# A change to a kernel

A Trainium2 kernel in raw Bass. Each change is traced through the code before it is run; then its result is given, and at the end why.

## The kernel

This version passes the check below. Parts that the changes do not touch are left out, as marked.

~~~python
from contextlib import ExitStack, contextmanager
import concourse.bass as bass
import numpy as np
from concourse import mybir
F32 = mybir.dt.float32
F32R = mybir.dt.float32r
BF16 = mybir.dt.bfloat16
I32 = mybir.dt.int32
I16 = mybir.dt.int16
ALU = mybir.AluOpType
ACT = mybir.ActivationFunctionType
AX_X = mybir.AxisListType.X
P = 128
N = 512
D = 768
KC = D // P
NT = N // P
# ... lines 18 to 20 left out
HD = D // HEADS
ORF = 384
GAT = 8
C1 = D // GAT
C2 = C1 + 2
NCLS = 6
# ... lines 27 to 46 left out
V_GATE, V_ROUTE, V_BAL, NVEC = 0, 8, 12, 24
TURNS = dict(mix0=3 + 1 + 8, gnn0=16, ffn0=7, mix1=4, gnn1=2, ffn1=4, gnn2=1, mix2=4, ffn2=24, mix3=4, gnn3=1, mlp3=8, ffn3=6)
WHOLE = ("ffn1", "ffn3")
class Side:
    def __init__(self, eng, name, own, events):
        self.eng, self.name, self.own, self.events = eng, name, own, events
        self.seen, self.i, self.per, self.pending = {}, None, {}, {}
    def due(self, sem, k=1):
        n = self.seen[sem.name] = self.seen.get(sem.name, 0) + k
        return n if self.i is None else self.i * self.per.get(sem.name, 0) + n
# ... lines 57 to 59 left out
    def step(self, ins):
        ins.then_inc(self.own, 1)
        self.eng.wait_ge(self.own, self.due(self.own))
# ... lines 63 to 66 left out
        before, held = dict(self.seen), dict(self.pending)
# ... lines 68 to 78 left out
LOOP_EVENTS = {
    "edges/pe": {"dve_to_pe": 2},
# ... lines 81 to 105 stand in the diff
        "bank_free_by_act0": 1, "bank_free_by_act1": 1, "bank_free_by_act2": 1},
    "experts0/act": {"dve_to_act": 6, "tile_for_act": 6, "bank_free_by_act0": 1, "bank_free_by_act1": 1,
        "bank_free_by_act2": 1, "bank_free_by_act3": 1, "bank_free_by_act4": 1, "bank_free_by_act5": 1},
    "experts0/dve": {"tile_for_dve": 18, "bank_free_by_dve0": 2, "bank_free_by_dve1": 2, "bank_free_by_dve2": 2,
        "bank_free_by_dve3": 2, "bank_free_by_dve4": 2, "bank_free_by_dve5": 2, "act_to_dve": 6,
        "bank_free_by_dve6": 6},
# ... lines 112 to 117 left out
    "attention1/act": {"dve_to_act": 6, "tile_for_act": 2, "bank_free_by_act3": 1, "bank_free_by_act0": 1},
    "gat1/act": {"tile_for_act": 4, "bank_free_by_act2": 1, "bank_free_by_act3": 1, "bank_free_by_act4": 1,
        "bank_free_by_act5": 1},
    "attention1/dve": {"dve_own": 2, "tile_for_dve": 10, "bank_free_by_dve0": 1, "bank_free_by_dve1": 2,
        "bank_free_by_dve2": 1, "bank_free_by_dve3": 1, "bank_free_by_dve4": 2, "bank_free_by_dve5": 1,
        "act_to_dve": 8, "bank_free_by_dve6": 1, "bank_free_by_dve7": 1},
    "gat1/dve": {"dve_own": 22, "tile_for_dve": 4, "bank_free_by_dve0": 1, "bank_free_by_dve1": 1, "act_to_dve": 8,
        "bank_free_by_dve6": 1, "bank_free_by_dve7": 1},
# ... lines 126 to 136 left out
    "attention2/act": {"dve_to_act": 6, "tile_for_act": 2, "bank_free_by_act3": 1, "bank_free_by_act0": 1},
    "experts2/act": {"dve_to_act": 6, "tile_for_act": 6, "bank_free_by_act3": 1, "bank_free_by_act4": 1,
        "bank_free_by_act5": 1, "bank_free_by_act0": 1, "bank_free_by_act1": 1, "bank_free_by_act2": 1},
    "attention3/act": {"dve_to_act": 6, "tile_for_act": 2, "bank_free_by_act3": 1, "bank_free_by_act0": 1},
    "mlp3/act": {"tile_for_act": 6, "act_own": 6},
    "attention2/dve": {"dve_own": 2, "tile_for_dve": 10, "bank_free_by_dve0": 1, "bank_free_by_dve1": 2,
        "bank_free_by_dve2": 1, "bank_free_by_dve3": 1, "bank_free_by_dve4": 2, "bank_free_by_dve5": 1,
        "act_to_dve": 8, "bank_free_by_dve6": 1, "bank_free_by_dve7": 1},
    "experts2/dve": {"tile_for_dve": 13, "bank_free_by_dve0": 2, "bank_free_by_dve1": 2, "bank_free_by_dve2": 2,
        "bank_free_by_dve3": 2, "bank_free_by_dve4": 2, "bank_free_by_dve5": 2, "act_to_dve": 6,
        "bank_free_by_dve6": 1},
    "attention3/dve": {"dve_own": 2, "tile_for_dve": 10, "bank_free_by_dve0": 1, "bank_free_by_dve1": 2,
        "bank_free_by_dve2": 1, "bank_free_by_dve3": 1, "bank_free_by_dve4": 2, "bank_free_by_dve5": 1,
        "act_to_dve": 8, "bank_free_by_dve6": 1, "bank_free_by_dve7": 1},
    "mlp3/dve": {"tile_for_dve": 6, "bank_free_by_dve0": 1, "bank_free_by_dve1": 1, "bank_free_by_dve2": 1,
        "bank_free_by_dve3": 1, "bank_free_by_dve4": 1, "bank_free_by_dve5": 1, "act_to_dve": 6},
}
def build(nc, t, out, only=None, LOOP_EVENTS={}):
    parts = [p for p in TURNS if only is None or p in only]
# ... lines 156 to 163 left out
    with ctx:
        def sb(name, shape, dt=F32, where=ctx):
            return where.enter_context(nc.sbuf_tensor(name, shape, dt))
        def sem(name):
            return ctx.enter_context(nc.semaphore(name))
        raw = sb("raw", [P, 2, 3, KC, P])
        w_hi = sb("w_hi", [P, 2, 3, KC, P], F32R)
        w_lo = sb("w_lo", [P, 2, 3, KC, P], F32R)
        x = sb("x", [P, KC, N])
        acc = sb("acc", [P, KC, N])
        scr = sb("scr", [P, KC, N])
        aux = sb("aux", [P, 4, N])
# ... lines 176 to 181 stand in the diff
        small = sb("small", [P, KC, NSMALL])
        small_hi = sb("small_hi", [P, KC, NSMALL], F32R)
        small_lo = sb("small_lo", [P, KC, NSMALL], F32R)
        vecs = sb("vecs", [P, NVEC])
        counts = sb("counts", [P, NT, N], I16)
        no_edge = sb("no_edge", [P, NT, N], BF16)
        junk = sb("junk", [1, 16])
        ident = sb("ident", [P, P])
        ones = sb("ones", [P, P])
        ones_r = sb("ones_r", [P, P], F32R)
        ones_b = sb("ones_b", [P, 2], BF16)
        nv = sb("nv", [P, 16, NT])
        al = sb("al", [P, 2, NT, GAT])
        with ExitStack() as s:
            e_hi = sb("e_hi", [P, NT, N], F32R, s)
            e_lo = sb("e_lo", [P, NT, N], F32R, s)
# ... lines 198 to 206 left out
        with ExitStack() as s:
            q2 = sb("q2", [P, N], F32, s)
            k2 = sb("k2", [P, N], F32, s)
# ... lines 210 to 215 stand in the diff
            kv = sb("kv", [P, 2, P], F32, s)
# ... lines 217 to 230 left out
                rt = sb("rt", [P, 6, 32], F32, s2)
# ... lines 232 to 237 stand in the diff
        setup_done = sem("setup_done")
        pool_done = sem("pool_done")
        raw_in = [sem(f"raw_in{b}") for b in range(6)]
        w_high, w_split, w_used = sem("w_high"), sem("w_split"), sem("w_used")
        raw_used = sem("raw_used")
        tile_for = {"act": sem("tile_for_act"), "dve": sem("tile_for_dve")}
        bank_free = {r: [sem(f"bank_free_by_{r}{b}") for b in range(8)] for r in ("act", "dve")}
        act_to_dve, act_to_pe = sem("act_to_dve"), sem("act_to_pe")
        dve_to_act, dve_to_pe = sem("dve_to_act"), sem("dve_to_pe")
# ... lines 247 to 252 stand in the diff
        def _(sp):
# ... lines 254 to 270 left out
        def _(pool):
            pool.memset(ident[:, :], 0.0).then_inc(pool_done, 1)
# ... lines 273 to 297 left out
        def _(pe):
            S = Side(pe, "pe", None, LOOP_EVENTS)
            S.pending = {}
            def use(b):
                if S.pending.get(b):
                    reader = S.pending.pop(b)
                    pe.wait_ge(bank_free[reader][b], S.due(bank_free[reader][b]))
            def done(mm, b, reader):
                mm.then_inc(tile_for[reader], 1)
                S.pending[b] = reader
            def blocks(n=1):
                pe.wait_ge(w_split, S.due(w_split, n))
            owed = [0]
            def blocks_used(n=1, last=True):
                if not last:
                    owed[0] += n
                    return
                pe.matmul(ps[0:2, 7, 0:2], ones_b[:, :], ones_b[:, :], start=True, stop=True,
                          skip_group_check=True).then_inc(w_used, n)
            def whole_block(turn, b):
                pe.wait_ge(raw_in[b], turn * 16 + 16)
            def whole_block_used():
                pe.matmul(ps[0:2, 7, 0:2], ones_b[:, :], ones_b[:, :], start=True, stop=True,
                          skip_group_check=True).then_inc(raw_used, 1)
            def first_turn(p):
                return sum(TURNS[q] for q in parts[:parts.index(p)])
            def mm3(o, wh, wl, xh, xl, first, last):
                mm = pe.matmul(o, wh, xh, start=first, stop=False, skip_group_check=True)
                if owed[0]:
                    mm.then_inc(w_used, owed[0])
                    owed[0] = 0
                pe.matmul(o, wh, xl, start=False, stop=False, skip_group_check=True)
                return pe.matmul(o, wl, xh, start=False, stop=last, skip_group_check=True)
            def tile_t(b, g, j, X, reader, chunks=range(KC), c0=0, c1=N, since=None):
                use(b)
                for n, k in enumerate(chunks):
                    if since:
                        pe.wait_ge(dve_to_pe, since[k])
                    mm = mm3(ps[:, b, c0:c1], w_hi[:, g, j, k], w_lo[:, g, j, k], X[0][:, k, c0:c1], X[1][:, k, c0:c1],
                             n == 0, n == len(chunks) - 1)
# ... lines 338 to 344 stand in the diff
                        pe.wait_ge(dve_to_pe, since[2])
                    for j in range(3):
                        use(j)
                    for k in range(KC):
                        pe.wait_ge(dve_to_pe, since[k])
                        for j in range(3):
                            mm = mm3(ps[:, j], w_hi[:, 0, j, k], w_lo[:, 0, j, k], X[0][:, k], X[1][:, k], k == 0, k == KC - 1)
# ... lines 352 to 362 stand in the diff
                    for m in range(NT):
                        use(m)
                    for k in range(KC):
                        pe.wait_ge(dve_to_pe, since[k])
# ... lines 367 to 389 left out
            def graph_t(reader):
                hn = [B[h][:, :, :].rearrange("p k n -> p (k n)").rearrange("p (m d) -> p m d", m=NT) for h in range(2)]
                for j in range(KC):
                    use(j)
                    for m in range(NT):
                        mm = mm3(ps[:, j], hn[0][:, m, j * P:j * P + P], hn[1][:, m, j * P:j * P + P],
                                 e_hi[:, m], e_lo[:, m], m == 0, m == NT - 1)
                    done(mm, j, reader)
# ... lines 398 to 424 left out
            def gat_rows(g):
                if g == 0:
                    bcast(6, "dve")
                else:
                    bcast(2, "act")
                    bcast(3, "act", 1)
            def gat_den():
                use(6)
                for m in range(NT):
                    pe.wait_ge(dve_to_pe, S.due(dve_to_pe))
                    pe.matmul(ps[:, 6], ones_r[:, :], e_hi[:, m], start=m == 0, stop=False, skip_group_check=True)
# ... lines 436 to 441 stand in the diff
                        blocks(2)
                        for m in range(NT):
# ... lines 444 to 448 left out
                            for k in range(KC):
                                if g == m == 0:
                                    pe.wait_ge(dve_to_pe, normed[k])
# ... lines 452 to 527 left out
            def gelu_mlp(X, what):
                with S.loop(what, 4) as i:
                    turn_t(X, "act", normed, last=False)
                    for j in range(KC):
                        S.pending.pop(j)
                    turn_t(H, "dve", chunks_due(), staged=True)
# ... lines 534 to 608 left out
            def unpend():
                for b in list(S.pending):
                    use(b)
            def part(p):
                return p in parts
# ... lines 614 to 617 left out
            pe.wait_ge(loaded, 64)
            norm_twice()
# ... lines 620 to 642 stand in the diff
                graph_t("dve")
            if part("ffn0"):
# ... lines 645 to 831 left out
        def _(act):
# ... lines 833 to 835 left out
            def freed(ins, b):
                ins.then_inc(bank_free["act"][b], 1)
                act.wait_ge(bank_free["act"][b], S.due(bank_free["act"][b]))
            def mark(sem):
                marks[0] = (marks[0] + 1) % 7
                act.activation(junk[:, marks[0]:marks[0] + 1], ones[0:1, 0:1], ACT.Copy).then_inc(sem, 1)
            def load_rows(n):
                if not first_rows[0]:
                    act.wait_ge(rows_free, S.due(rows_free))
                first_rows[0] = False
                n = bass.ds(n, 1)
                act.dma_start(rows[:, :, :], t["rows"][n].rearrange("o a d -> (o a) d").partition_broadcast(P))\
                   .then_inc(rows_in, 16)
            def col(name, n=0):
                c = COL[name] + n
                return cols[:, c:c + 1] if isinstance(c, int) else cols[:, bass.ds(c, 1)]
# ... lines 852 to 908 left out
            def head_output(bias, from_psum=False):
                for s in range(KC + 1):
                    if s < KC:
                        q = 2 * (s % 2)
                        if from_psum:
                            act.wait_ge(tile_for["act"], S.due(tile_for["act"]))
                            src = ps[:, s]
                        else:
                            act.wait_ge(dve_to_act, S.due(dve_to_act))
                            src = scr[:, s]
# ... lines 919 to 924 left out
                            r.then_inc(act_to_dve, 1)
# ... lines 926 to 931 stand in the diff
                       .then_inc(orf_in, 16)
# ... lines 933 to 963 left out
            def gelu_mlp(what, bias, func):
                with S.loop(what, 4) as i:
                    for j in range(KC):
                        act.wait_ge(tile_for["act"], S.due(tile_for["act"]))
                        S.step(act.activation(ps[:, j], ps[:, j], func, bias=col(bias, i * KC + j)))
                        act.copy(H[0][:, j], ps[:, j]).then_inc(act_to_dve, 1)
# ... lines 970 to 978 left out
            def router_exp():
                act.wait_ge(dve_to_act, S.due(dve_to_act))
                act.activation(gate_s[:, 1], gate_s[:, 0], ACT.Exp).then_inc(act_to_dve, 1)
            act.dma_start(src_i[:, :], t["src"]).then_inc(edges_in, 16)
# ... lines 983 to 986 left out
            act.dma_start(vecs[:, :], t["vecs"].partition_broadcast(P)).then_inc(loaded, 16)
            act.wait_ge(loaded, 64)
# ... lines 989 to 1012 stand in the diff
                for m in range(NT):
                    act.copy(bn[:, m], an[:, m]).then_inc(act_to_dve, 1)
                edge_weights()
            if "ffn0" in parts:
                norm(x, acc, A)
                act.wait_ge(dve_to_act, S.due(dve_to_act))
                act.activation(gate_s[:, 2], gate_s[:, 1], ACT.Exp, scale=-1.0).then_inc(act_to_dve, 1)
# ... lines 1020 to 1143 left out
        def _(dve):
# ... lines 1145 to 1148 left out
            def freed(ins, b):
                ins.then_inc(bank_free["dve"][b], 1)
                dve.wait_ge(bank_free["dve"][b], S.due(bank_free["dve"][b]))
            def mark(sem):
                marks[0] = (marks[0] + 1) % 7
                dve.memset(junk[:, 8 + marks[0]:9 + marks[0]], 0.0).then_inc(sem, 1)
            def col(name, n=0):
                c = COL[name] + n
                return cols[:, c:c + 1] if isinstance(c, int) else cols[:, bass.ds(c, 1)]
            def low(X, j, v, beta=None):
                dve.wait_ge(act_to_dve, S.due(act_to_dve))
                if beta:
                    dve.scalar_tensor_tensor(out=X[1][:, j], in0=v, scalar=col(beta, j), in1=X[0][:, j], op0=ALU.add,
                                             op1=ALU.subtract).then_inc(dve_to_pe, 1)
                    return
                dve.tensor_tensor(X[1][:, j], v, X[0][:, j], ALU.subtract).then_inc(dve_to_pe, 1)
# ... lines 1165 to 1222 left out
            def features_n():
                for g in range(2):
                    for m in range(NT):
                        c = slice(384 * g, 384 * g + 384)
                        dve.wait_ge(act_to_dve, S.due(act_to_dve))
                        ins = dve.tensor_tensor(bn[1][:, m, c], sn[:, m, c], bn[0][:, m, c], ALU.subtract)
                return ins
# ... lines 1230 to 1259 left out
            def edge_weights():
                def low_e(m):
                    dve.tensor_tensor(e_lo[:, m], scr[:, m], e_hi[:, m], ALU.subtract).then_inc(dve_to_pe, 1)
                for m in range(NT):
# ... lines 1264 to 1270 left out
                    if m >= 1:
# ... lines 1272 to 1280 stand in the diff
                    if s < KC and not from_psum:
# ... lines 1282 to 1290 left out
                    if s >= 2:
                        j = s - 2
# ... lines 1293 to 1298 stand in the diff
                    c = slice(384 * g, 384 * g + 384)
                    dve.wait_ge(tile_for["dve"], S.due(tile_for["dve"]))
                    freed(dve.tensor_tensor(accn[:, m, c], ps[:, b, 0:384], accn[:, m, c], ALU.add), b)
            def add_t(dst, bias=None):
                for j in range(KC):
                    dve.wait_ge(tile_for["dve"], S.due(tile_for["dve"]))
                    if bias:
                        ins = dve.scalar_tensor_tensor(out=dst[:, j], in0=ps[:, j], scalar=col(bias, j), in1=dst[:, j],
                                                       op0=ALU.add, op1=ALU.add)
                    else:
                        ins = dve.tensor_tensor(dst[:, j], ps[:, j], dst[:, j], ALU.add)
# ... lines 1310 to 1470 left out
            with S.loop("edges", EC // 2) as i:
                for c in range(2):
                    dve.wait_ge(tile_for["dve"], S.due(tile_for["dve"]))
                    for r, f in enumerate((src_f, dst_f)):
                        ins = dve.tensor_scalar(hot[:, c, r], iota[:, :], f[:, bass.ds(i * 2 + c, 1)], None, ALU.is_equal)
                    ins.then_inc(dve_to_pe, 1)
            dve.wait_ge(tile_for["dve"], S.due(tile_for["dve"], 2))
            for m in range(NT):
                dve.tensor_copy(aux[:, m], ps[:, m]).then_inc(bank_free["dve"][m], 1)
                dve.wait_ge(bank_free["dve"][m], S.due(bank_free["dve"][m]))
                dve.tensor_copy(counts[:, m], aux[:, m]).then_inc(dve_to_pe, 1)
# ... lines 1482 to 1488 left out
            if "mix0" in parts:
# ... lines 1490 to 1517 stand in the diff
                    dve.wait_ge(act_to_dve, S.due(act_to_dve))
                    dve.tensor_tensor(bn[1][:, m], accn[:, m], bn[0][:, m], ALU.subtract)
# ... lines 1520 to 1764 left out
def weight_stream(v, parts):
    out = []
    def cols_of(w):
        out.extend(w[:, 384 * g:384 * g + 384] for g in range(w.shape[1] // 384))
# ... lines 1769 to 1783 left out
    if "mix0" in parts:
        w = v["L0_mix_qkv_w"]
        thirds(w[:, 0:D], w[:, D:2 * D], w[:, 2 * D:])
        cols_of(v["L0_mix_proj_w"])
# ... lines 1788 to 1798 stand in the diff
        def packed(j):
# ... lines 1800 to 1815 left out
        cols_of(np.concatenate([padded(w, 256, 1) for w in ups], 1))
# ... lines 1817 to 1857 left out
def lay_out(v, parts):
# ... lines 1859 to 1865 left out
    rows = np.zeros((NROWS, 2, D), np.float32)
    rows[0:8, 0], rows[0:8, 1] = v["L0_gnn_a_src1"], v["L0_gnn_a_dst1"]
    rows[ROW_L0B, 0], rows[ROW_L0B, 1] = v["L0_gnn_a_src2"][0], v["L0_gnn_a_dst2"][0]
    rows[ROW_L1, 0], rows[ROW_L1, 1] = v["L1_gnn_a_src1"].reshape(D), v["L1_gnn_a_dst1"].reshape(D)
    rows[ROW_L1B, 0], rows[ROW_L1B, 1] = v["L1_gnn_a_src2"][0], v["L1_gnn_a_dst2"][0]
    rows[ROW_KV0] = v["L0_mix_qkv_b"].reshape(3, D)[1:]
    rows[ROW_KV2, 0], rows[ROW_KV2, 1] = v["L2_mix_bk"], v["L2_mix_bv"]
    rows[ROW_KV3] = v["L3_mix_qkv_b"].reshape(3, D)[1:]
# ... lines 1874 to 1877 left out
    made = {
        "x": t_layout(v["x"].T),
# ... lines 1880 to 1885 stand in the diff
        "vecs": vecs,
        "orf": v["L0_mix_w_orf"].reshape(3, 4, HD, ORF).transpose(0, 2, 1, 3).reshape(3, HD, 4 * ORF),
# ... lines 1888 to 1895 left out
def kernel(**inputs):
# ... lines 1897 to 1903 stand in the diff
    build(nc, t, out, list(TURNS), LOOP_EVENTS)
    r = run_bass_kernel_spmd(nc, [{k + "_dram": a for k, a in arrays.items()}], core_ids=[0])
    return r.results[0]["out_dram"].transpose(1, 0, 2).reshape(D, N).T
~~~

## The check

Each version is built for the chip and then run in the instruction-level simulator with its race detector on. The run must end, and the outputs must be finite and agree with the reference within bounds. A version can fail by a data race, a semaphore race, a deadlock, NaN or inf, wrong values, a read of memory that it has not written, or a refusal by the build. The simulator fills memory that was never written with NaN and refuses most reads of bytes that still belong to an earlier tile.

## Change 1, to the kernel above

~~~diff
--- before.py
+++ after.py
@@ -81,25 +81,11 @@
     "performer/pe": {"dve_to_pe": 4, "act_to_pe": 4, "bank_free_by_dve7": 4, "w_split": 6, "bank_free_by_dve0": 4,
         "bank_free_by_dve1": 4, "bank_free_by_dve2": 2, "bank_free_by_act3": 8, "bank_free_by_act4": 8,
         "bank_free_by_act5": 8, "bank_free_by_act6": 4},
-    "mlp0/pe": {"dve_to_pe": 6, "bank_free_by_dve4": 1, "bank_free_by_dve5": 1, "bank_free_by_dve0": 1, "bank_free_by_dve1": 1, "bank_free_by_dve2": 1, "bank_free_by_dve3": 1, "w_split": 12},
     "performer/act": {"dve_to_act": 4, "tile_for_act": 28, "orf_in": 16, "bank_free_by_act3": 8,
         "bank_free_by_act4": 8, "bank_free_by_act5": 8, "bank_free_by_act6": 4},
-    "mlp0/act": {"tile_for_act": 6, "act_own": 6},
     "edges/dve": {"tile_for_dve": 2},
     "performer/dve": {"dve_own": 8, "tile_for_dve": 14, "bank_free_by_dve0": 4, "bank_free_by_dve1": 4,
         "bank_free_by_dve2": 2, "act_to_dve": 2, "bank_free_by_dve7": 4},
-    "mlp0/dve": {"tile_for_dve": 6, "bank_free_by_dve0": 1, "bank_free_by_dve1": 1, "bank_free_by_dve2": 1,
-        "bank_free_by_dve3": 1, "bank_free_by_dve4": 1, "bank_free_by_dve5": 1, "act_to_dve": 6},
-    "gat0/pe": {"dve_to_pe": 13, "bank_free_by_dve4": 2, "bank_free_by_dve5": 2, "bank_free_by_dve6": 2,
-        "bank_free_by_dve0": 3, "bank_free_by_dve1": 3, "bank_free_by_dve2": 2, "bank_free_by_dve3": 2,
-        "w_split": 12, "bank_free_by_act3": 2, "bank_free_by_act4": 1, "bank_free_by_act5": 1,
-        "bank_free_by_act0": 2, "bank_free_by_act1": 2, "bank_free_by_act2": 2},
-    "gat0/act": {"dve_to_act": 17, "tile_for_act": 10, "bank_free_by_act3": 2, "bank_free_by_act4": 1,
-        "bank_free_by_act5": 1, "bank_free_by_act0": 2, "bank_free_by_act1": 2, "bank_free_by_act2": 2,
-        "rows_free": 1},
-    "gat0/dve": {"dve_own": 16, "tile_for_dve": 16, "bank_free_by_dve0": 3, "bank_free_by_dve1": 3,
-        "bank_free_by_dve2": 2, "bank_free_by_dve3": 2, "bank_free_by_dve4": 2, "bank_free_by_dve5": 2,
-        "act_to_dve": 27, "bank_free_by_dve6": 2, "rows_in": 16},
     "experts0/pe": {"dve_to_pe": 7, "bank_free_by_dve4": 2, "bank_free_by_dve5": 2, "bank_free_by_dve6": 6,
         "bank_free_by_dve0": 2, "bank_free_by_dve1": 2, "bank_free_by_dve2": 2, "bank_free_by_dve3": 2,
         "w_split": 18, "bank_free_by_act3": 1, "bank_free_by_act4": 1, "bank_free_by_act5": 1,
@@ -176,6 +162,13 @@
         with ExitStack() as s:
             A, B, H = ((sb(f"{n}_hi", [P, KC, N], F32R, s), sb(f"{n}_lo", [P, KC, N], F32R, s)) for n in "ABH")
         exp_02, head_f, exp_1 = ((sb(f"{n}_0", [P, KC, N]), sb(f"{n}_1", [P, KC, N])) for n in ("exp_02", "head_f", "exp_1"))
+        with ExitStack() as s:
+            x_n = sb("x_n", [P, NT, D], F32R, s)
+        w1_ring = sb("w1_ring", [P, 4, D])
+        u_all = sb("u_all", [P, KC, 2 * GAT])
+        u_hi = sb("u_hi", [P, KC, 2 * GAT], F32R)
+        u_lo = sb("u_lo", [P, KC, 2 * GAT], F32R)
+        ident_r = sb("ident_r", [P, P], F32R)
         row = sb("row", [P, N])
         rows = sb("rows", [P, 2, D])
         cols = sb("cols", [P, NCOL])
@@ -210,6 +203,8 @@
             orf = sb("orf", [P, 4, ORF], F32, s)
             k_feat = sb("k_feat", [P, NT, ORF], F32, s)
         with ExitStack() as s:
+            u_rows = sb("u_rows", [P, 2, 2, D], F32, s)
+        with ExitStack() as s:
             k_n = sb("k_n", [P, 2, NT, P], F32, s)
             v_n = sb("v_n", [P, 2, NT, P + 2], F32, s)
             q_t = sb("q_t", [P, 2, N], F32, s)
@@ -232,6 +227,13 @@
         ps = ctx.enter_context(nc.psum_tensor("ps", [P, 8, N], F32))
         scr_n = scr[:, :, :].rearrange("p k n -> p (k n)").rearrange("p (m d) -> p m d", m=NT)
         hidden = exp_1[0]
+        elu_exp = exp_02[1]
+        x_n_lo = A[0][:, :, :].rearrange("p k n -> p (k n)").rearrange("p (m d) -> p m d", m=NT)
+        diag = scr[:, 4:6].rearrange("p a n -> p (a n)").rearrange("p (m c) -> p m c", m=NT)
+        def w1_slot(n):
+            return w1_ring[:, n] if n < 4 else scr_n[:, n - 4]
+        def w1_blocks_at(slot):
+            return [n for n in range(GAT * KC) if 3 * n // 4 == slot]
         head_n = [v[:, :, :].rearrange("p k n -> p (k n)")[:, 0:2 * GAT * C2].rearrange(
             "p (m h c) -> p m h c", m=2, h=GAT) for v in head_f]
         loaded, edges_in, rows_in, orf_in, sel_in = (sem(n) for n in ("loaded", "edges_in", "rows_in", "orf_in", "sel_in"))
@@ -247,6 +249,11 @@
         rows_free, orf_free = sem("rows_free"), sem("orf_free")
         act_own, dve_own = sem("act_own"), sem("dve_own")
         stored = sem("stored")
+        w1_in = [sem(f"w1_in{b}") for b in range(8)]
+        u_rows_in = [sem(f"u_rows_in{b}") for b in range(2)]
+        w1_free, u_high, u_split = sem("w1_free"), sem("u_high"), sem("u_split")
+        nodes_made, diag_made = sem("nodes_made"), sem("diag_made")
+        exps_made, e_raw, e_split = sem("exps_made"), sem("e_raw"), sem("e_split")
         block = ctx.enter_context(nc.Block())
         n_setup = 7
         @block.sync
@@ -338,7 +345,7 @@
                 done(mm, b, reader)
             def chunks_due():
                 return [S.due(dve_to_pe) for k in range(KC)]
-            def turn_t(X, reader, since=None, last=True, staged=False):
+            def turn_t(X, reader, since=None, last=True, staged=False, after=None):
                 if since:
                     blocks(3)
                     if staged:
@@ -352,11 +359,15 @@
                             if k == KC - 1:
                                 done(mm, j, reader)
                     blocks_used(3, False)
+                    if after:
+                        after(2)
                 for g in range(1 if since else 0, 2):
                     for j in range(3):
                         blocks()
                         tile_t(3 * g + j, g, j, X, reader)
                         blocks_used(1, last and g == 1 and j == 2)
+                        if after:
+                            after(3 * g + j)
             def turn_n(X, reader, mid=None, since=None, last=True):
                 if since:
                     blocks(3)
@@ -436,6 +447,97 @@
                     mm = pe.matmul(ps[:, 6], ones_r[:, :], e_lo[:, m], start=False, stop=m == NT - 1,
                                    skip_group_check=True)
                 done(mm, 6, "dve")
+            def attention_terms():
+                pe.wait_ge(u_split, S.due(u_split))
+                use(6)
+                for m in range(NT):
+                    c = slice(m * P, m * P + P)
+                    for k in range(KC):
+                        mm = mm3(ps[:, 6, m * 16:m * 16 + 16], A[0][:, k, c], A[1][:, k, c], u_hi[:, k], u_lo[:, k],
+                                 k == 0, k == KC - 1)
+                done(mm, 6, "dve")
+            def head_row(b, reader, block=0):
+                pe.wait_ge(diag_made, S.due(diag_made))
+                use(b)
+                done(pe.matmul(ps[:, b], ones[:, :], diag[:, :, block * P:block * P + P], start=True, stop=True), b, reader)
+            def head_rows():
+                head_row(6, "act")
+                head_row(7, "act", 1)
+            def x_to_nodes(units):
+                for u in units:
+                    half, w = divmod(u, KC)
+                    use(6 + u % 2)
+                    for c in range(4):
+                        m, j = divmod(4 * w + c, KC)
+                        mm = pe.matmul(ps[:, 6 + u % 2, c * P:c * P + P], A[half][:, j, m * P:m * P + P], ident_r[:, :],
+                                       start=True, stop=True, skip_group_check=True)
+                    done(mm, 6 + u % 2, "act")
+            def head_den():
+                use(7)
+                for m in range(NT):
+                    pe.wait_ge(e_split, S.due(e_split))
+                    pe.matmul(ps[:, 7], ones_r[:, :], e_hi[:, m], start=m == 0, stop=False, skip_group_check=True)
+                    mm = pe.matmul(ps[:, 7], ones_r[:, :], e_lo[:, m], start=False, stop=m == NT - 1,
+                                   skip_group_check=True)
+                done(mm, 7, "dve")
+            def head_graph():
+                for j in range(KC):
+                    use(j)
+                    for m in range(NT):
+                        c = slice(j * P, j * P + P)
+                        mm = mm3(ps[:, j], x_n[:, m, c], x_n_lo[:, m, c], e_hi[:, m], e_lo[:, m], m == 0, m == NT - 1)
+                    done(mm, j, "dve")
+            def given_back_by_dve(banks):
+                for b in banks:
+                    S.pending[b] = "dve"
+            def head_in(first, after):
+                if first:
+                    blocks(3)
+                    for j in range(3):
+                        use(j)
+                    for k in range(KC):
+                        if k >= 3:
+                            use(k)
+                        for j in range(3):
+                            mm = mm3(ps[:, j], w_hi[:, 0, j, k], w_lo[:, 0, j, k], B[0][:, k], B[1][:, k], k == 0, k == KC - 1)
+                            if k == KC - 1:
+                                done(mm, j, "act")
+                    blocks_used(3, False)
+                    after(2)
+                else:
+                    for k in range(KC):
+                        use(k)
+                for g in range(1 if first else 0, 2):
+                    for j in range(3):
+                        blocks()
+                        tile_t(3 * g + j, g, j, B, "act")
+                        blocks_used(1, False)
+                        after(3 * g + j)
+                given_back_by_dve(range(KC))
+            def head_out_last():
+                blocks(3)
+                for m in range(NT):
+                    use(m)
+                for k in range(KC):
+                    if k >= NT:
+                        use(k)
+                    for m in range(NT):
+                        c = slice(m * P, m * P + P)
+                        mm = mm3(ps[:, m, 0:384].rearrange("p (j c) -> p j c", j=3), H[0][:, k, c], H[1][:, k, c],
+                                 w_hi[:, 0, :, k], w_lo[:, 0, :, k], k == 0, k == KC - 1)
+                        if k == KC - 1:
+                            done(mm, m, "dve")
+                blocks_used(3, False)
+                blocks(3)
+                for m in range(NT):
+                    b = (4 + m) % 6
+                    use(b)
+                    c = slice(m * P, m * P + P)
+                    for k in range(KC):
+                        mm = mm3(ps[:, b, 0:384].rearrange("p (j c) -> p j c", j=3), H[0][:, k, c], H[1][:, k, c],
+                                 w_hi[:, 1, :, k], w_lo[:, 1, :, k], k == 0, k == KC - 1)
+                    done(mm, b, "dve")
+                blocks_used(3)
             def linear_attention(X, what):
                 with S.loop(what, 3) as i:
                     for g in range(2):
@@ -620,23 +722,33 @@
             if part("mix0"):
                 turn_t(H, "dve", performer(B, "performer"))
                 norm_of(acc)
-                gelu_mlp(B, "mlp0")
-            if part("gnn0"):
-                turn_n(A, "act", since=normed)
-                gat_rows(0)
-                gat_rows(1)
-                gat_den()
-                graph_t("dve")
-                unpend()
-                with S.loop("gat0", GAT - 1) as i:
-                    head = chunks_due()
-                    turn_n(A, "act", last=False)
-                    pe.wait_ge(dve_to_pe, head[-1])
-                    turn_n(H, "dve", lambda g, m: gat_rows(g) if (g, m) in ((0, 1), (1, 0)) else None)
-                    gat_den()
-                    graph_t("dve")
-                    unpend()
-                turn_n(H, "dve", since=chunks_due())
+                for i in range(3):
+                    turn_t(B, "act", None if i else normed, last=False)
+                    for j in range(KC):
+                        S.pending.pop(j)
+                    turn_t(H, "dve", chunks_due(), staged=True)
+                turn_t(B, "act", last=False, after=lambda f: attention_terms() if f == 0 else
+                       head_row(6, "dve") if f == 2 else head_rows() if f == 5 else None)
+                for j in range(KC):
+                    S.pending.pop(j)
+                turn_t(H, "dve", chunks_due(), last=False, staged=True,
+                       after=lambda f: x_to_nodes(range(4 * f - 12, 4 * f - 8)) if f >= 3 else None)
+                head_den()
+                head_row(6, "dve")
+                pe.wait_ge(nodes_made, S.due(nodes_made))
+                head_graph()
+                head_rows()
+                for h in range(GAT):
+                    head_in(h == 0, lambda f: head_row(6, "dve") if f == 2 and h + 2 < GAT else None)
+                    if h + 1 < GAT:
+                        head_den()
+                        head_graph()
+                    if h + 2 < GAT:
+                        head_rows()
+                    if h + 1 < GAT:
+                        turn_n(H, "dve", last=False)
+                    else:
+                        head_out_last()
                 gat_rows(0)
                 gat_rows(1)
                 gat_den()
@@ -926,6 +1038,68 @@
                     if s >= 1:
                         act.wait_ge(dve_to_act, S.due(dve_to_act))
                         act.activation(H[0][:, s - 1], scr[:, s - 1], ACT.Identity, bias=-1.0).then_inc(act_to_dve, 1)
+            def load_w1(n):
+                act.dma_start(w1_slot(n % 8), t["w1"][n]).then_inc(w1_in[n % 8], 16)
+            def load_u_rows(h):
+                act.dma_start(u_rows[:, h % 2], t["rows"][bass.ds(h, 1)].rearrange("o a d -> (o a) d").partition_broadcast(P))\
+                   .then_inc(u_rows_in[h % 2], 16)
+            def next_w1(slot):
+                for n in w1_blocks_at(slot - 2):
+                    if n + 8 < GAT * KC:
+                        act.wait_ge(w1_free, n + 2)
+                        load_w1(n + 8)
+                    if n % KC == KC - 1 and n // KC + 2 < GAT:
+                        act.wait_ge(w1_free, n + 2)
+                        load_u_rows(n // KC + 2)
+            def gelu_turn(i, slots=True):
+                for j in range(KC):
+                    act.wait_ge(tile_for["act"], S.due(tile_for["act"]))
+                    S.step(act.activation(ps[:, j], ps[:, j], ACT.Gelu_apprx_tanh, bias=col("L0_mix_fc1_b", i * KC + j)))
+                    act.copy(H[0][:, j], ps[:, j]).then_inc(act_to_dve, 1)
+                    if slots:
+                        next_w1(12 * i + j)
+                if slots:
+                    for j in range(KC):
+                        next_w1(12 * i + KC + j)
+            def head_high(m):
+                act.wait_ge(e_raw, S.due(e_raw))
+                act.copy(e_hi[:, m], scr[:, m]).then_inc(exps_made, 1)
+            def head_weights(h):
+                act.wait_ge(tile_for["act"], S.due(tile_for["act"], 2))
+                for m in range(NT):
+                    q = 2 * (m % 2)
+                    e1 = act.activation(aux[:, q], ps[:, 6], ACT.Exp, bias=al[:, 0, m, h:h + 1])
+                    if m == NT - 1:
+                        freed(e1, 6)
+                    e2 = act.activation(aux[:, q + 1], ps[:, 7], ACT.Exp, bias=nv[:, 3, m:m + 1])
+                    if m < NT - 1:
+                        e2.then_inc(exps_made, 1)
+                    else:
+                        freed(e2, 7)
+                    if m >= 1:
+                        head_high(m - 1)
+                head_high(NT - 1)
+            def aggregate_high():
+                for j in range(KC):
+                    act.wait_ge(dve_to_act, S.due(dve_to_act))
+                    act.copy(B[0][:, j], ps[:, j]).then_inc(act_to_dve, 1)
+            def head_elu(h):
+                for s in range(KC + 1):
+                    if s < KC:
+                        b = col("L0_gnn_b1", h * KC + s)
+                        act.wait_ge(tile_for["act"], S.due(tile_for["act"]))
+                        S.step(act.activation(elu_exp[:, s], ps[:, s], ACT.Exp, bias=b))
+                        act.activation(ps[:, s], ps[:, s], ACT.Relu, bias=b).then_inc(act_to_dve, 1)
+                    if s >= 1:
+                        act.wait_ge(dve_to_act, S.due(dve_to_act))
+                        act.activation(H[0][:, s - 1], ps[:, s - 1], ACT.Identity, bias=-1.0).then_inc(act_to_dve, 1)
+            def x_nodes():
+                for u in range(2 * KC):
+                    half, w = divmod(u, KC)
+                    o = x_n[:, :, :].rearrange("p m d -> p (m d)") if half == 0 else A[0][:, :, :].rearrange("p k n -> p (k n)")
+                    act.wait_ge(tile_for["act"], S.due(tile_for["act"]))
+                    freed(act.copy(o[:, w * N:w * N + N], ps[:, 6 + u % 2]), 6 + u % 2)
+                mark(nodes_made)
             def performer(what):
                 with S.loop(what, 3) as i:
                     act.dma_start(orf[0:HD, :, :], t["orf"][bass.ds(i, 1)].rearrange("o c (h r) -> (o c) h r", h=4))\
@@ -989,24 +1163,33 @@
             act.wait_ge(setup_done, n_setup)
             S.step(act.copy(small_hi[:, :, :], small[:, :, :]))
             mark(act_to_dve)
+            act.copy(ident_r[:, :], ident[:, :])
             norm_twice("L0_mix_ln1_b")
             if "mix0" in parts:
                 load_rows(ROW_KV0)
                 performer("performer")
                 norm(acc, scr, B, "L0_mix_ln2_b")
-                gelu_mlp("mlp0", "L0_mix_fc1_b", ACT.Gelu_apprx_tanh)
-            if "gnn0" in parts:
-                load_rows(0)
-                features_n()
-                edge_weights()
-                head_output(lambda j: col("L0_gnn_b1", j))
-                with S.loop("gat0", GAT - 1) as i:
-                    load_rows(i + 1)
-                    act.wait_ge(dve_to_act, S.due(dve_to_act))
-                    features_n()
-                    edge_weights()
-                    head_output(lambda j: col("L0_gnn_b1", i * KC + KC + j))
+                act.wait_ge(w1_free, 1)
+                for h in range(2):
+                    load_u_rows(h)
+                for n in range(8):
+                    load_w1(n)
+                for i in range(3):
+                    gelu_turn(i)
                 load_rows(ROW_L0B)
+                act.wait_ge(w1_free, GAT * KC + 1)
+                act.copy(u_hi[:, :, :], u_all[:, :, :]).then_inc(u_high, 1)
+                gelu_turn(3, False)
+                head_weights(0)
+                x_nodes()
+                aggregate_high()
+                head_weights(1)
+                for h in range(GAT):
+                    head_elu(h)
+                    if h + 1 < GAT:
+                        aggregate_high()
+                    if h + 2 < GAT:
+                        head_weights(h + 2)
                 act.wait_ge(dve_to_act, S.due(dve_to_act))
                 an = acc[:, :, :].rearrange("p k n -> p (k n)").rearrange("p (m d) -> p m d", m=NT)
                 bn = B[0][:, :, :].rearrange("p k n -> p (k n)").rearrange("p (m d) -> p m d", m=NT)
@@ -1272,9 +1455,9 @@
                         low_e(m - 1)
                 dve.wait_ge(act_to_dve, S.due(act_to_dve))
                 low_e(NT - 1)
-            def inverse_sums():
+            def inverse_sums(b=6):
                 dve.wait_ge(tile_for["dve"], S.due(tile_for["dve"]))
-                freed(dve.tensor_scalar(row[:, :], ps[:, 6], 1e-16, None, ALU.add), 6)
+                freed(dve.tensor_scalar(row[:, :], ps[:, b], 1e-16, None, ALU.add), b)
                 S.step(dve.reciprocal(row[:, :], row[:, :]))
             def head_output(from_psum=False):
                 for s in range(KC + 2):
@@ -1293,6 +1476,83 @@
                         dve.wait_ge(act_to_dve, S.due(act_to_dve))
                         dve.scalar_tensor_tensor(out=H[1][:, j], in0=scr[:, j], scalar=-1.0, in1=H[0][:, j], op0=ALU.add,
                                                  op1=ALU.subtract).then_inc(dve_to_pe, 1)
+            def attention_vectors(slot):
+                for n in w1_blocks_at(slot):
+                    h, k = divmod(n, KC)
+                    if k == 0:
+                        dve.wait_ge(u_rows_in[h % 2], (h // 2 + 1) * 16)
+                    dve.wait_ge(w1_in[n % 8], (n // 8 + 1) * 16)
+                    for r in range(2):
+                        ins = dve.tensor_tensor_reduce(flat[:, r * D:r * D + D], w1_slot(n % 8), u_rows[:, h % 2, r], 1.0, 0.0,
+                                                       ALU.mult, ALU.add, u_all[:, k, r * GAT + h:r * GAT + h + 1])
+                        if r == 0:
+                            S.step(ins)
+                    ins.then_inc(w1_free, 1)
+                    dve.wait_ge(w1_free, n + 2)
+            def head_diag(v, block):
+                dve.tensor_tensor(diag[:, :, block * P:block * P + P], ident[:, :].unsqueeze(1).to_broadcast([P, NT, P]),
+                                  v.unsqueeze(2).to_broadcast([P, NT, P]), ALU.mult).then_inc(diag_made, 1)
+            def head_source(h):
+                head_diag(al[:, 0, :, h], 0)
+            def head_rows(h):
+                src, tgt = al[:, 0, :, h], al[:, 1, :, h]
+                most, src_02, total, top, row_1, row_02 = (nv[:, n] for n in range(2, 8))
+                dve.wait_ge(tile_for["dve"], S.due(tile_for["dve"]))
+                dve.memset(junk[:, 15:16], 0.0)
+                for m in range(NT):
+                    ins = dve.tensor_tensor_reduce(aux[:, m], ps[:, 6], no_edge[:, m], 1.0, -3e38, ALU.add, ALU.max,
+                                                   most[:, m:m + 1])
+                freed(ins, 6)
+                S.step(dve.tensor_tensor(total, tgt, most, ALU.add))
+                S.step(dve.scalar_tensor_tensor(out=top, in0=total, scalar=0.2, in1=total, op0=ALU.mult, op1=ALU.max))
+                dve.tensor_scalar(src_02, src, 0.2, None, ALU.mult)
+                dve.tensor_tensor(row_1, tgt, top, ALU.subtract)
+                S.step(dve.scalar_tensor_tensor(out=row_02, in0=tgt, scalar=0.2, in1=top, op0=ALU.mult, op1=ALU.subtract))
+                head_diag(row_1, 0)
+                head_diag(row_02, 1)
+            def head_low(m):
+                dve.wait_ge(exps_made, S.due(exps_made))
+                dve.tensor_tensor(e_lo[:, m], scr[:, m], e_hi[:, m], ALU.subtract).then_inc(e_split, 1)
+            def head_weights(m):
+                q = 2 * (m % 2)
+                if m < NT - 1:
+                    dve.wait_ge(exps_made, S.due(exps_made))
+                else:
+                    dve.wait_ge(bank_free["act"][7], S.due(bank_free["act"][7]))
+                S.step(dve.tensor_tensor(aux[:, q], aux[:, q], aux[:, q + 1], ALU.max))
+                dve.scalar_tensor_tensor(out=scr[:, m], in0=aux[:, q], scalar=1.0, in1=counts[:, m], op0=ALU.min,
+                                         op1=ALU.mult).then_inc(e_raw, 1)
+                if m >= 1:
+                    head_low(m - 1)
+            def aggregated():
+                for s in range(KC + 1):
+                    if s < KC:
+                        dve.wait_ge(tile_for["dve"], S.due(tile_for["dve"]))
+                        dve.tensor_tensor(ps[:, s], ps[:, s], row[:, :], ALU.mult).then_inc(dve_to_act, 1)
+                    if s >= 1:
+                        dve.wait_ge(act_to_dve, S.due(act_to_dve))
+                        freed(dve.tensor_tensor(B[1][:, s - 1], ps[:, s - 1], B[0][:, s - 1], ALU.subtract), s - 1)
+            def head_elu(between):
+                for s in range(KC + 1):
+                    if s < KC:
+                        dve.wait_ge(act_to_dve, S.due(act_to_dve))
+                        dve.scalar_tensor_tensor(out=ps[:, s], in0=elu_exp[:, s], scalar=1.0, in1=ps[:, s], op0=ALU.min,
+                                                 op1=ALU.add).then_inc(dve_to_act, 1)
+                    if s >= 1:
+                        dve.wait_ge(act_to_dve, S.due(act_to_dve))
+                        freed(dve.scalar_tensor_tensor(out=H[1][:, s - 1], in0=ps[:, s - 1], scalar=-1.0, in1=H[0][:, s - 1],
+                                                       op0=ALU.add, op1=ALU.subtract), s - 1)
+                    if s == 3:
+                        between()
+            def head_out(h, t):
+                g, m = divmod(t, NT)
+                b = t % 6
+                c = slice(384 * g, 384 * g + 384)
+                dve.wait_ge(tile_for["dve"], S.due(tile_for["dve"]))
+                if h == 0:
+                    freed(dve.tensor_copy(accn[:, m, c], ps[:, b, 0:384]), b)
+                else:
+                    freed(dve.tensor_tensor(accn[:, m, c], ps[:, b, 0:384], accn[:, m, c], ALU.add), b)
             def add_n(g, tiles=range(NT)):
                 for m in tiles:
                     b = (4 * g + m) % 6
@@ -1490,28 +1750,58 @@
                 performer("performer")
                 add_t(acc, "L0_mix_proj_b")
                 norm(acc, scr, B, 1e-5, "L0_mix_ln2_g", "L0_mix_ln2_b")
-                gelu_mlp("mlp0", "L0_mix_fc2_b")
-            if "gnn0" in parts:
-                S.step(dve.memset(acc[:, :, :], 0.0))
-                features_n()
-                terms(sn)
-                target_rows()
-                edge_weights()
-                inverse_sums()
-                head_output()
-                with S.loop("gat0", GAT - 1) as i:
-                    mark(dve_to_act)
-                    features_n()
-                    terms(sn)
-                    add_n(0, (0, 1))
-                    target_rows()
-                    add_n(0, (2, 3))
-                    edge_weights()
-                    add_n(1)
-                    inverse_sums()
-                    head_output()
-                add_n(0)
-                add_n(1)
+                dve.memset(junk[:, 14:15], 0.0).then_inc(w1_free, 1)
+                dve.wait_ge(w1_free, 1)
+                for j in range(KC):
+                    ins = dve.scalar_tensor_tensor(out=x[:, j], in0=acc[:, j], scalar=col("L0_mix_fc2_b", j), in1=x[:, j],
+                                                   op0=ALU.add, op1=ALU.add)
+                S.step(ins)
+                for i in range(3):
+                    for j in range(KC):
+                        low(H, j, ps[:, j])
+                        attention_vectors(12 * i + j)
+                    for j in range(KC):
+                        dve.wait_ge(tile_for["dve"], S.due(tile_for["dve"]))
+                        freed(dve.tensor_tensor(x[:, j], ps[:, j], x[:, j], ALU.add), j)
+                        attention_vectors(12 * i + KC + j)
+                dve.wait_ge(u_high, S.due(u_high))
+                dve.tensor_tensor(u_lo[:, :, :], u_all[:, :, :], u_hi[:, :, :], ALU.subtract).then_inc(u_split, 1)
+                low(H, 0, ps[:, 0])
+                dve.wait_ge(tile_for["dve"], S.due(tile_for["dve"]))
+                for r in range(2):
+                    ins = dve.tensor_copy(al[:, r], ps[:, 6, 0:64].rearrange("p (m r h) -> p m r h", m=NT, r=2)[:, :, r])
+                freed(ins, 6)
+                head_source(0)
+                low(H, 1, ps[:, 1])
+                low(H, 2, ps[:, 2])
+                head_rows(0)
+                for j in range(3, KC):
+                    low(H, j, ps[:, j])
+                for m in range(NT):
+                    head_weights(m)
+                head_low(NT - 1)
+                head_source(1)
+                add_t(x)
+                inverse_sums(7)
+                head_rows(1)
+                aggregated()
+                for m in range(NT):
+                    head_weights(m)
+                head_low(NT - 1)
+                for h in range(GAT):
+                    more = h + 2 < GAT
+                    if more:
+                        head_source(h + 2)
+                    head_elu(lambda: head_rows(h + 2) if more else None)
+                    if h + 1 < GAT:
+                        inverse_sums(7)
+                        aggregated()
+                    for u in range(2 * NT):
+                        if more and u < NT:
+                            head_weights(u)
+                        if more and u == NT:
+                            head_low(NT - 1)
+                        head_out(h, u)
                 mark(dve_to_act)
                 terms(accn)
                 for m in range(NT):
@@ -1788,11 +2078,9 @@
         mlp(v["L0_mix_fc1_w"], v["L0_mix_fc2_w"])
     if "gnn0" in parts:
         w1, w2 = v["L0_gnn_W1"], v["L0_gnn_W2"]
-        cols_of(w1[:, 0:D])
-        for h in range(1, GAT):
+        for h in range(GAT):
             cols_of(w1[:, h * D:h * D + D])
-            cols_of(w2[h * D - D:h * D])
-        cols_of(w2[7 * D:])
+            cols_of(w2[h * D:h * D + D])
     if "ffn0" in parts:
         def wide(w, s):
             return padded(np.concatenate(list(w) + [s], 1), n, 1)
@@ -1880,6 +2168,7 @@
         "src": v["src"].reshape(P, EC),
         "dst": v["dst"].reshape(P, EC),
         "stream": weight_stream(v, parts),
+        "w1": v["L0_gnn_W1"].reshape(KC, P, GAT, D).transpose(2, 0, 1, 3).reshape(GAT * KC, P, D),
         "cols": column_table(v),
         "small": t_layout(small),
         "rows": rows,
@@ -1897,7 +2186,7 @@
     import concourse.bacc as bacc
     from concourse.bass_utils import run_bass_kernel_spmd
     arrays = lay_out({k: np.asarray(a) for k, a in inputs.items()}, list(TURNS))
-    nc = bacc.Bacc("TRN2", target_bir_lowering=False, num_devices=1)
+    nc = bacc.Bacc("TRN2", target_bir_lowering=False, num_devices=1, dynamic_dma_scratch_size=1024)
     t = {k: nc.dram_tensor(k + "_dram", a.shape, mybir.dt.from_np(a.dtype), kind="ExternalInput").ap()
          for k, a in arrays.items()}
     out = nc.dram_tensor("out_dram", (P, KC, N), F32, kind="ExternalOutput").ap()
~~~

### Trace

1. Hunks in order.
 - `LOOP_EVENTS`: the mlp0 and gat0 tables go.
 - SBUF: `x_n` is scoped and freed; `w1_ring`, `u_all`, `u_hi`, `u_lo`, `ident_r` are new, and `u_rows` is scoped.
 - Views: `elu_exp`, `x_n_lo`, `diag`, `w1_slot`.
 - Semaphores: `w1_in`, `u_rows_in`, `w1_free`, `u_high`, `u_split`, `nodes_made`, `diag_made`, `exps_made`, `e_raw`, `e_split`.
 - PE: `after=` hooks, new head functions (banks 0 to 7), unrolled mlp0 and heads.
 - ACT: `w1` loads, `head_weights`, `x_nodes`, `aggregate_high`, `head_elu`.
 - DVE: `inverse_sums(b)`, `attention_vectors`, `head_rows`, `head_weights`, `aggregated`, `head_elu`, `head_out`.
 - Host: weight stream order, `w1` array, DMA scratch of 1024.

2. Removed loops. The mlp0 and gat0 bodies are now Python loops, so `due` with `self.i is None` returns plain running counts. Each engine counts its own waits on a semaphore by name. That makes one rule testable: a side that uses `S.due(sem)` must count every increment of that semaphore, or its number falls behind.

3. Overlays. A, B and H are six 12 KiB tensors in a closed scope, and `exp_02`, `head_f`, `exp_1` follow with the same sizes. Under that stack order `elu_exp = exp_02[1]` lies on `A[1]`, and `x_n` (4*768*4 = 12288 bytes) lies under `w1_ring` (12288 bytes). Is `x_n` written while the ring is still read? ACT passes `act.wait_ge(w1_free, GAT * KC + 1)` (49) before `gelu_turn(3, False)` and so before `x_nodes`; that closes it. The space total cannot be formed, since several sizes are left out.

4. `w1` ring. DVE increments `w1_free` once before the loops, then once per block. Block n leaves n + 2. ACT reloads n + 8 after `w1_free >= n + 2`, the same slot `n % 8`. `w1_blocks_at(0)` is n = 0, 1; slot 1 is n = 2; a middle slot 18 is n = 24, 25; slot 35 is n = 47. All 48 blocks are covered. DVE's wait `(n // 8 + 1) * 16` matches one semaphore per slot. `u_rows` buffer `h % 2` is reloaded after block n = 6h + 5 is finished. These close.

5. `diag` occupies scr flat 2048 to 3071, disjoint from the raw weights in `scr[:, 0:4]`. Ring slots 6 and 7 overlap it, but all 48 blocks are read before `head_source(0)` on DVE. Closed.

6. A_hi becomes `x_n_lo`. Does ACT overwrite `A[0]` while PE reads it? Units 0 to 5 read `A[0]`, units 6 to 11 read `A[1]`. The ACT copy of unit 6 is the first that writes `A[0]`, and it waits for the tile of unit 6, whose matmuls follow units 0 to 5 on PE. The Trainium skill's tensor engine page states that matmuls start and complete in program order. Closed.

7. Handshake for head 0. PE: `attention_terms` at f = 0, `head_row(6)` at f = 2, `head_rows` at f = 5. DVE makes `diag_made` 1 at `head_source(0)`, then 2 and 3 at `head_rows(0)`. ACT takes six tiles in `gelu_turn(3)`, then two for `head_weights(0)`; PE's `done` order is the same. No cycle appears.

8. `head_weights` on ACT and DVE. ACT's `exps_made` order per head: e2(0), e2(1), high(0), e2(2), high(1), high(2), high(3), seven in all. DVE waits 1 for m = 0; 2 and 3 for m = 1; 4 and 5 for m = 2; then m = 3 uses
 `dve.wait_ge(bank_free["act"][7], S.due(bank_free["act"][7]))`
 and `head_low(2)`, `head_low(3)` take 6 and 7. So the last pair `aux[:, 2]`, `aux[:, 3]` for m = 3 depends wholly on the bank 7 semaphore.
 aux reuse: e1(2) writes `aux[:, 0]` after `head_high(0)` waited for `e_raw`, which DVE raised after reading `aux[:, 0]`. Closed for that reuse.

9. Is bank 7's semaphore incremented only by `head_weights`? No: `x_nodes` has
 `freed(act.copy(o[:, w * N:w * N + N], ps[:, 6 + u % 2]), 6 + u % 2)`
 for u = 0 to 11, so u = 1, 3, 5, 7, 9, 11 add six increments to `bank_free["act"][7]`. ACT's order is `head_weights(0)`, `x_nodes()`, `aggregate_high()`, `head_weights(1)`.
 Values: head 0 leaves 1, `x_nodes` leaves 7, head 1 leaves 8, head 2 leaves 9, head 7 leaves 14.
 ACT and PE count all of these: ACT waits in `freed`, and PE's `use(7)` waits for every pending reader. DVE does not wait in `x_nodes`; its printed gnn0 code calls `due` on this semaphore only in `head_weights(3)`.

10. Could DVE's count have been advanced elsewhere? The kept performer tables list `bank_free_by_act` 3 to 6 only, and the performer/dve table has none of the act banks. `freed` on DVE uses `bank_free["dve"]`; `inverse_sums(7)` is a DVE bank event. From this, head 0 waits for 1 and head 1 waits for 2.

11. At head 1, is the semaphore already at 7 by then? DVE runs `aggregated()` before `head_weights` of head 1, and it waits on `act_to_dve` from `aggregate_high`, which ACT issues after `x_nodes`. The value 2 is therefore always passed. Head 7 waits for 8, when `x_nodes` plus heads 0 to 6 have already left 13. Every head from 1 on is six behind.

12. Does another edge order DVE's m = 3 read? The last `exps_made` value before it is 5, raised by `head_high(1)`, issued in ACT's m = 2 trip. ACT's m = 3 trip then issues
 `e1 = act.activation(aux[:, q], ps[:, 6], ACT.Exp, ...)` and e2 into `aux[:, 3]`, both afterwards. DVE reads and writes `aux[:, 2]` with
 `S.step(dve.tensor_tensor(aux[:, q], aux[:, q], aux[:, q + 1], ALU.max))`.
 `S.step` waits on DVE's own semaphore, and `tile_for` comes from PE, which by then has not waited for ACT's m = 3 exponentials. Nothing orders DVE's access with ACT's m = 3 writes. The Trainium skill's architecture page says that engines run in parallel and synchronize only through semaphores. This is an unordered read and write of SBUF.

13. Remaining places. `aggregated` and `head_elu` alternate engines on one bank through `dve_to_act` and `act_to_dve`, with the last free coming from DVE, matching `given_back_by_dve`. `nv[:, 3]` for the next head is rewritten after the wait of step 9, so its protection against e2(3) is weaker too. `head_out` follows tile order t with bank `t % 6`. The host order, W1 then W2 per head, matches `head_in` then `turn_n`/`head_out_last`.

14. Forecast: allocation and hand-offs through head 0 hold as far as the printed lines show. At head 1, DVE waits for bank 7's count 2 while `x_nodes` has brought it to 7, so its m = 3 maximum over `aux[:, 2:4]` is unordered with ACT's exponentials. The missing order exists on every schedule, and the race detector should meet it before any comparison of values. The increments come from one engine in order, so a data race rather than a semaphore race is expected.

Verdict before the run: it fails with a data race (chance of passing: 4 in 100).

### Result

The version failed with a data race.

~~~text
RaceCondition: Single-core race (core 0)
READ(aux) without proper synchronization with prior op WRITE(aux) which is Activation instruction #330, but this READ is only synchronized with Activation instructions through #329.
Prior Instruction I-13187 : ACT Activation out=[dt.float32@aux_set+1024:[[2048, 128], [1, 512]]] in=[dt.float32@ps_set+3072:[[4096, 128], [1, 512]], dt.float32@al_set+25:[[64, 128], [1, 1]], 1, 0] func=ActivationFunctionType.Exp  update:S[bank_free_by_act6]++1
Current Instruction I-15857 : DVE TensorTensor wait:S[bank_free_by_act7]>=2 out=[dt.float32@aux_set+1024:[[2048, 128], [1, 512]]] in=[dt.float32@aux_set+1024:[[2048, 128], [1, 512]], dt.float32@aux_set+1536:[[2048, 128], [1, 512]]] op=AluOpType.max  update:S[dve_own]++1
~~~

## Trying a fix

Steps 9 to 12 already found this: the DVE maximum at `bank_free_by_act7>=2` reads `aux` beside ACT's m = 3 exponentials, #330 being `e1`, which increments `bank_free_by_act6`. DVE's own count must take in the six increments of `x_nodes` once, between heads 0 and 1, so that head 1 waits for 8.

~~~diff
--- before.py
+++ after.py
@@ -1786,4 +1786,5 @@
                 head_rows(1)
                 aggregated()
+                dve.wait_ge(bank_free["act"][7], S.due(bank_free["act"][7], KC))
                 for m in range(NT):
                     head_weights(m)
~~~

The added wait is for 1 + 6 = 7, already reached because `aggregated` follows ACT's `x_nodes`, so it cannot block. Heads 1 to 7 then wait for 8 to 14, the values their own `e2` brings, which also covers `nv[:, 3]` and the next overwrite of `aux`. Tile and hand-off counts agree through the printed loops and no space is added. The risk is a second fault in later heads, in the left-out lines after them, or in the values. Chance of passing: 77 in 100.

The patched version passed the check.

The run confirms the recount through head 7, in the simulator only, as the patched version was not run on a chip. It cures the fault: each head's last maximum now waits for its own `e2`. The added wait is already met and gives up no overlap. The forecast's "also covers `nv[:, 3]`" credits the recount with an order that already stood: `head_low(NT - 1)` comes before either reuse.

## Why change 1 failed

The deciding rule is that a wait orders a read only if its value cannot be reached without the producer. It follows from the code's counts. Before the change the removed "gat0/dve" table listed `act_to_dve` and no `bank_free_by_act`, so DVE's order behind ACT in that loop did not rest on an ACT bank count. The Trainium skill's architecture page says that engines synchronize only through semaphores, so a chip could read stale or half-written `aux`.

The trace in hindsight. The forecast was right. Step 9 decided it, with steps 8, 11 and 12, and their counts recount correctly.

Step 13 is false in "its protection against e2(3) is weaker too". `nv[:, 3]` is rewritten only after `head_low(NT - 1)` waits for the head's seventh `exps_made`. That increment comes from `head_high(3)`, issued after ACT's `freed(e2, 7)`. The protection did not rest on the bank 7 wait and stood before the patch.

Step 10 rested partly on left-out lines, and the printed `>=2` confirms its count. The pass also supports, in the simulator only, the closures in steps 3 to 7 and the rest of step 13.

To carry over. When an engine waits on a semaphore, here one that marks a bank as free, as a sign that one particular instruction finished, count every other instruction that increments it, here the copies in `x_nodes`, and check that the awaited value cannot be met without that instruction.
